# A change to a kernel

A Trainium2 kernel in raw Bass. Each change is traced through the code before it is run; then its result is given, and at the end why.

## The inputs

The reference program's inputs, by name, type and shape:

~~~text
x: float32 [8, 512, 256]
ctx_1024: float32 [8, 512, 256]
L0_attn_Wq: float32 [256, 256]
L0_attn_bq: float32 [256]
L0_attn_Wk: float32 [256, 256]
L0_attn_bk: float32 [256]
L0_attn_Wv: float32 [256, 256]
L0_attn_bv: float32 [256]
L0_attn_Wp: float32 [256, 256]
L0_attn_bp: float32 [256]
L0_xattn_W_Q: float32 [16, 256, 64]
L0_xattn_W_K: float32 [16, 256, 64]
L0_xattn_W_V: float32 [16, 256, 64]
L0_xattn_W_O: float32 [16, 64, 256]
L0_xattn_b_Q: float32 [16, 64]
L0_xattn_b_K: float32 [16, 64]
L0_xattn_b_V: float32 [16, 64]
L0_xattn_b_O: float32 [256]
L0_ffn_Wg: float32 [8, 256]
L0_ffn_W1: float32 [8, 512, 256]
L0_ffn_b1: float32 [8, 512]
L0_ffn_W2: float32 [8, 512, 256]
L0_ffn_b2: float32 [8, 512]
L0_ffn_W3: float32 [8, 256, 512]
L0_ffn_b3: float32 [8, 256]
~~~

## The kernel

This version passes the check below. Parts that the changes do not touch are left out, as marked.

~~~python
from contextlib import ExitStack
import numpy as np
import concourse.bass as bass
from concourse import mybir
F32 = mybir.dt.float32
BF16 = mybir.dt.bfloat16
FP8 = mybir.dt.float8e4
U32 = mybir.dt.uint32
I32 = mybir.dt.int32
ALU = mybir.AluOpType
ACT = mybir.ActivationFunctionType
AX_X = mybir.AxisListType.X
P = 128
NB, SEQ, DIM = 8, 512, 256
TOK = NB * SEQ
TT = SEQ // P
DC = DIM // P
LIN_D = 16
HEADS, HD = 16, 64
PAIRS = HEADS // 2
INNER = HEADS * HD
STEPS = PAIRS * TT
NE, FF, TOPK = 8, 512, 2
FC = FF // P
ROWTILES = TOK // P
MOE_TILES = TOK * TOPK // P + NE - 1
LIST_COLS = MOE_TILES + 2
DUMP = TOK * TOPK
EPS = 1e-5
FAR = 1e30
C_IDENT, C_CAUSAL, C_TRI, C_BLOCK, C_IOTA, C_LANE = 0, P, 2 * P, 3 * P, 4 * P, 5 * P
C_COLS = 5 * P + 8
# ... lines 33 to 43 left out
    t[:, C_LANE + 3] = 2 * np.arange(P) + 2
    t[:, C_LANE + 4] = -0.5
    t[:, C_LANE + 5] = -0.5
    t[:, C_LANE + 6] = -0.5
    t[:, C_LANE + 7] = -0.5
    return t
def at(i, per, k):
    return i * per + k
def decoder_kernel(nc, x, xT, cT, Wq, Wk, Wv, Wp, bq, bk, bv, bp, WQ, WK, WV, WO, bQ, bK, bV, bO,
                   WgT, W1T, b1, W2T, b2, W3T, b3, consts, out):
    x2_d = nc.dram_tensor("x2_rows", (TOK, DIM), F32, kind="Internal").ap()
    y_d = nc.dram_tensor("expert_rows", (DUMP + P, DIM), F32, kind="Internal").ap()
    with ExitStack() as ctx:
        def sb(name, shape, dt=F32):
            return ctx.enter_context(nc.sbuf_tensor(name, shape, dt))
        def sem(name):
            return ctx.enter_context(nc.semaphore(name))
        PS = ctx.enter_context(nc.psum_tensor("PS", [P, 8, 512], F32))
        cst = sb("cst", [P, C_COLS])
        ident = cst[:, C_IDENT:C_IDENT + P]
        ident_b = sb("ident_b", [P, P], BF16)
        causal_b = sb("causal_b", [P, P], BF16)
# ... lines 66 to 69 left out
        w1_sb = sb("w1_sb", [P, NE * DC * FF])
        ARENA = 40 * 1024
        arena = sb("arena", [P, ARENA])
        used = [0, 0]
        def view(stage, *shape, dt=F32):
            n = int(np.prod(shape)) * (4 if dt in (F32, U32, I32) else 2 if dt == BF16 else 1) // 4
            a = used[stage]
            used[stage] += n
            assert used[stage] <= ARENA, used
            v = arena[:, a:a + n]
            if dt != F32:
                v = v.bitcast(dt)
            if len(shape) > 1:
                names = "abc"[:len(shape)]
                v = v.rearrange(f"p ({' '.join(names)}) -> p {' '.join(names)}",
                                **dict(zip(names[1:], shape[1:])))
            return v
# ... lines 87 to 102 left out
        x1q_s = view(0, TT, DIM, dt=FP8)
        x1qT_s = view(0, DC, SEQ, dt=BF16)
        stats, mv, rstd = view(0, TT, 8), view(0, TT, 2), view(0, TT)
        QT, KT = view(0, 2, SEQ), view(0, 2, SEQ)
        V_s = view(0, 2, TT, P)
        ZT = view(0, PAIRS, SEQ)
        prob, pnorm = view(0, 2, 2, SEQ), view(0, 2, 2, SEQ)
        smin, ssum, sinv = view(0, 2, 2), view(0, 2, 2), view(0, 2, 2)
        PT = [view(0, TT, SEQ) for _ in range(4)]
        used[0] -= 4 * TT * SEQ
        kv_s = view(0, TT, 2 * DIM)
        ek_s, rk_s = view(0, TT, DIM), view(0, TT, DIM)
        eq_s, rq_s = view(0, DC, SEQ), view(0, DC, SEQ)
        qe_s, qm_s = view(0, DC, SEQ), view(0, DC, SEQ)
        x2T_s = rk_s.rearrange("p a b -> p (a b)").rearrange("p (a b) -> p a b", a=DC)
        stage_w = [prob.rearrange("p a b c -> p (a b c)"), pnorm.rearrange("p a b c -> p (a b c)")]
        w2_sb = view(1, NE * DC * FF)
        w3_sb = view(1, NE * FC * DIM)
        b1_b, b2_b, b3_b = view(1, NE * FF), view(1, NE * FF), view(1, NE * DIM)
        mark = used[1]
        top = view(1, ROWTILES, NE)
        topi = view(1, ROWTILES, NE, dt=U32)
# ... lines 125 to 128 left out
        before = view(1, ROWTILES, NE)
# ... lines 130 to 146 left out
        xgT = sb("xgT", [P, 2, DIM])
# ... lines 148 to 161 left out
        p_xt, p_proj, p_s, p_t, p_z = sem("x1qT_mm"), sem("proj_mm"), sem("score_mm"), sem("probT_mm"), sem("z_mm")
        p_y2, p_x2t, p_lg = sem("attn_out_mm"), sem("x2T_mm"), sem("logit_mm")
        a_q, a_k, a_m, a_xt, a_kq = sem("q_exp_relu"), sem("k_exp_relu"), sem("kTvW_sb"), sem("x1qT_sb"), sem("KQ_sb")
        a_e, a_t, a_x2t = sem("exp_done"), sem("probT0_sb"), sem("x2T_sb")
# ... lines 166 to 168 left out
        d_min, d_inv, d_t, d_v, d_z, d_x2, d_lg = sem("row_min"), sem("row_inv"), sem("probT1_sb"), sem("V_sb"), sem("Z_sb"), sem("x2_rows_sb"), sem("logits_sb")
        g_ca, g_cq, g_res, g_ve, g_rs, g_n, g_res2 = sem("ctx_added"), sem("ctx_rounded"), sem("x_plus_bias"), sem("var_eps"), sem("rstd"), sem("prob_normed"), sem("x1_plus_bias")
# ... lines 171 to 174 left out
        m_xt, m_xs, m_g, m_v, m_ht, m_o = sem("xgT_mm"), sem("xgT_sb"), sem("g_mm"), sem("v_mm"), sem("hT_mm"), sem("o_mm")
        m_gb, m_vb, m_si_, m_h, m_hs, m_yo = sem("g_bias"), sem("v_bias"), sem("silu"), sem("h_sb"), sem("hT_sb"), sem("yo_sb")
        c_mix, c_pre, c_st, c_mv, c_ve, c_rs, c_o = sem("mix_half"), sem("mix_pre"), sem("mix_stats"), sem("mix_mv"), sem("mix_ve"), sem("mix_rstd"), sem("mix_out")
        s_passed = sem("waits_passed")
        def wait_alone(eng, semaphore, value):
            eng.wait_ge(semaphore, value)
            eng.sem_inc(s_passed, 1)
        def tile(u, k):
            return u * 2 + k, u + k // 2, k % 2
        block = ctx.enter_context(nc.Block())
        ds = bass.ds
        N_WRAW = 12
        raw_w = [(w, wt, k, n) for w, wt in ((WQ, wQ), (WK, wK), (WV, wV)) for k in range(DC) for n in range(2)]
        @block.sync
        def _(sp):
            sp.dma_start(cst[:, :], consts).then_inc(s_const, 16)
            def load_batch(i):
                sp.dma_start(xT_s, xT[:, ds(i * SEQ, SEQ)].rearrange("(c p) t -> p c t", p=P)).then_inc(s_xT, 16)
                sp.dma_start(cT_s, cT[:, ds(i * SEQ, SEQ)].rearrange("(c p) t -> p c t", p=P)).then_inc(s_cT, 16)
                sp.dma_start(xr_s, x[ds(i * SEQ, SEQ), :].rearrange("(a p) d -> p a d", p=P)).then_inc(s_xr, 16)
            for w, dst in ((Wq, wq), (Wk, wk), (Wv, wv), (Wp, wp)):
                sp.dma_start(dst, w.rearrange("(c p) n -> p c n", p=P)).then_inc(s_wlin, 16)
            sp.dma_start(bq_c, bq.rearrange("(c p) -> p c", p=P), allow_slow_non_contiguous=True).then_inc(s_wlin, 16)
            sp.dma_start(bkv_b[:, 0:DIM], bk.partition_broadcast(P)).then_inc(s_wlin, 16)
            sp.dma_start(bkv_b[:, DIM:2 * DIM], bv.partition_broadcast(P)).then_inc(s_wlin, 16)
# ... lines 200 to 214 left out
            def store_x2(i):
                sp.wait_ge(d_x2, at(i, TT, TT))
                sp.dma_start(x2_d[ds(i * SEQ, SEQ), :].rearrange("(a p) d -> p a d", p=P), x2_s).then_inc(s_x2out, 16)
# ... lines 218 to 234 left out
            sp.dma_start(b3_b, b3.partition_broadcast(P)).then_inc(s_w23, 16)
            sp.wait_ge(m_out[0], 16 * ((MOE_TILES + 1) // 2))
            sp.wait_ge(m_out[1], 16 * (MOE_TILES // 2))
            def load_mix(i, h):
                sp.dma_start(yy[:, h], y_d[ds(i * SEQ * TOPK, SEQ * TOPK), :]
                             .rearrange("(a p j) d -> p a (j d)", p=P, j=TOPK)).then_inc(c_in[h], 16)
                sp.dma_start(xx[:, h], x2_d[ds(i * SEQ, SEQ), :].rearrange("(a p) d -> p a d", p=P)).then_inc(c_in[h], 16)
            load_mix(0, 0)
            load_mix(1, 1)
            for i in range(NB):
                sp.wait_ge(c_o, TT * (i + 1))
                sp.dma_start(out[i * SEQ:(i + 1) * SEQ, :].rearrange("(a p) d -> p a d", p=P), oo[:, i % 2]).then_inc(s_out[i % 2], 16)
                if i + 2 < NB:
                    load_mix(i + 2, i % 2)
# ... lines 249 to 251 left out
        def _(pe):
            mm = nc.tensor.matmul
            def linear_attention(i):
# ... lines 255 to 287 left out
                last.then_inc(p_xt, 1)
            def proj_k(i, p):
                if p == 0:
                    pe.wait_ge(g_cq, at(i, 1, 1))
                else:
                    pe.wait_ge(d_v, at(i, PAIRS, p))
                for k in range(DC):
                    last = mm(PS[:, 7, :], wK[:, k, p * P:(p + 1) * P], cq_s[:, k, :], start=k == 0, stop=k == DC - 1)
                last.then_inc(p_proj, 1)
            def proj_q(i, p):
                pe.wait_ge(a_kq, at(i, 2 * PAIRS, 2 * p + 1))
                if p == 0:
                    pe.wait_ge(a_xt, at(i, 1, 1))
                for k in range(DC):
                    last = mm(PS[:, 7, :], wQ[:, k, p * P:(p + 1) * P], x1qT_s[:, k, :], start=k == 0, stop=k == DC - 1)
                last.then_inc(p_proj, 1)
            def proj_v(i, p):
                pe.wait_ge(a_kq, at(i, 2 * PAIRS, 2 * p + 2))
                for t in range(TT):
                    for k in range(DC):
                        last = mm(PS[:, 7, t * P:(t + 1) * P], cq_s[:, k, t * P:(t + 1) * P], wV[:, k, p * P:(p + 1) * P],
                                  start=k == 0, stop=k == DC - 1)
                last.then_inc(p_proj, 1)
            def scores(i, s):
                p, t = divmod(s, TT)
                n = (t + 1) * P
                if t == 0:
                    pe.wait_ge(a_kq, at(i, 2 * PAIRS, 2 * p + 2))
                if s >= 2:
                    pe.wait_ge(a_e, at(i, 2 * STEPS, 2 * (s - 1)))
                for e in range(2):
                    bank = 2 * (s % 2) + e
                    mm(PS[:, bank, 0:n], QT[e * HD:(e + 1) * HD, p % 2, t * P:(t + 1) * P], KT[e * HD:(e + 1) * HD, p % 2, 0:n],
                       start=True, stop=False)
                    last = mm(PS[:, bank, n - P:n], ident_b[:, :], causal_b[:, :], start=False, stop=True)
                last.then_inc(p_s, 1)
            def transposes(i, s):
                p, t = divmod(s, TT)
                pe.wait_ge(g_n, at(i, STEPS, s + 1))
                if s >= 1:
                    pe.wait_ge(a_t, at(i, STEPS, s))
                    pe.wait_ge(d_t, at(i, STEPS, s))
                for e in range(2):
                    for j in range(t + 1):
                        last = nc.tensor.transpose(PS[:, 4 + e, j * P:(j + 1) * P], pnorm[:, s % 2, e, j * P:(j + 1) * P], ident)
                last.then_inc(p_t, 1)
            def weighted(i, p):
                pe.wait_ge(a_t, at(i, STEPS, TT * (p + 1)))
                pe.wait_ge(d_t, at(i, STEPS, TT * (p + 1)))
                pe.wait_ge(d_v, at(i, PAIRS, p + 1))
                if p >= 1:
                    pe.wait_ge(d_z, at(i, PAIRS, p))
                for j in range(TT):
                    for e in range(2):
                        last = mm(PS[e * HD:(e + 1) * HD, 6, j * P:SEQ], V_s[:, p % 2, j, e * HD:(e + 1) * HD],
                                  PT[2 * (p % 2) + e][:, j, j * P:SEQ], start=j == 0, stop=j == TT - 1)
                last.then_inc(p_z, 1)
            def attention(i):
                proj_k(i, 0)
                proj_q(i, 0)
                proj_v(i, 0)
                scores(i, 0)
                scores(i, 1)
                for s in range(STEPS):
                    p, t = divmod(s, TT)
                    if s + 2 < STEPS:
                        scores(i, s + 2)
                    transposes(i, s)
                    if p + 1 < PAIRS and t < 3:
                        (proj_k, proj_q, proj_v)[t](i, p + 1)
                    if t == 0 and p >= 1:
                        weighted(i, p - 1)
                weighted(i, PAIRS - 1)
            def attention_output(i):
                pe.wait_ge(d_z, at(i, PAIRS, PAIRS))
                for t in range(TT):
                    for p in range(PAIRS):
                        last = mm(PS[:, t // 2, (t % 2) * DIM:(t % 2 + 1) * DIM], ZT[:, p, t * P:(t + 1) * P], wO[:, p, :],
                                  start=p == 0, stop=p == PAIRS - 1)
                    last.then_inc(p_y2, 1)
                pe.wait_ge(d_x2, at(i, TT, TT))
                for k in range(DC):
                    for t in range(TT):
                        last = nc.tensor.transpose(PS[:, 2 + k, t * P:(t + 1) * P], x2_s[:, t, k * P:(k + 1) * P], ident)
                last.then_inc(p_x2t, 1)
                pe.wait_ge(a_x2t, at(i, 1, 1))
                for t in range(TT):
                    for k in range(DC):
                        last = mm(PS[:, 4, t * NE:(t + 1) * NE], x2T_s[:, k, t * P:(t + 1) * P], wg[:, k, :],
                                  start=k == 0, stop=k == DC - 1)
                last.then_inc(p_lg, 1)
                pe.wait_ge(d_lg, at(i, 1, 1))
# ... lines 380 to 389 left out
            mm(PS[:, 0, 0:ROWTILES * NE], tri_b[:, :], both_b, start=True, stop=True)
            mm(PS[:, 1, 0:ROWTILES * NE], ones_b[:, :], both_b, start=True, stop=True).then_inc(r_pre, 1)
            for n in range(ROWTILES * TOPK):
                pe.wait_ge(r_hot, n + 2)
                mm(PS[:, 2, 0:2 * LIST_COLS], lane_hot[:, n % 2, :], code_hot[:, n % 2, :],
                   start=n == 0, stop=n == ROWTILES * TOPK - 1).then_inc(r_list, 1)
            def expert_of(s):
                return pe.value_load(expert[0:1, ds(s, 1)], min_val=0, max_val=NE - 1)
            def tokensT(s, nth, h):
                pe.wait_ge(m_in[h], at(nth, 16, 16))
                for k in range(DC):
                    last = nc.tensor.transpose(PS[:, 0, k * P:(k + 1) * P], xg[:, h, k * P:(k + 1) * P], ident)
                last.then_inc(m_xt, 1)
            def up(s, nth, h):
                e = expert_of(s)
                pe.wait_ge(m_xs, at(s, 1, 1))
                for bank, w, done in ((1 + h, w1_sb, m_g), (3 + h, w2_sb, m_v)):
                    for k in range(DC):
                        last = mm(PS[:, bank, :], xgT[:, h, k * P:(k + 1) * P], w[:, ds(e * (DC * FF) + k * FF, FF)],
                                  start=k == 0, stop=k == DC - 1)
                    last.then_inc(done, 1)
            def down(s, nth, h):
                e = expert_of(s)
                pe.wait_ge(m_h, at(s, 1, 1))
                for f in range(FC):
                    last = nc.tensor.transpose(PS[:, 5, f * P:(f + 1) * P], h_s[:, h, f * P:(f + 1) * P], ident)
                last.then_inc(m_ht, 1)
                pe.wait_ge(m_hs, at(s, 1, 1))
                for f in range(FC):
                    last = mm(PS[:, 6, 0:DIM], hT_s[:, f * P:(f + 1) * P], w3_sb[:, ds(e * (FC * DIM) + f * DIM, DIM)],
                              start=f == 0, stop=f == FC - 1)
                last.then_inc(m_o, 1)
            pe.wait_ge(r_tab, 1)
            pe.wait_ge(s_w1, 16)
            pe.wait_ge(s_w23, 16 * 5)
            tokensT(*tile(0, 0))
            up(*tile(0, 0))
            tokensT(*tile(0, 1))
            with pe.Fori(0, (MOE_TILES - 1) // 2) as u:
                for k in (1, 2):
                    up(*tile(u, k))
                    down(*tile(u, k - 1))
                    tokensT(*tile(u, k + 1))
            pe.wait_ge(m_yo, MOE_TILES - 1)
            down(*tile(0, MOE_TILES - 1))
        @block.scalar
        def _(act):
            A = nc.scalar.activation
            def linear_attention(i):
                for m in range(DC):
                    act.wait_ge(p_q, at(i, DC, m + 1))
                    A(eq_s[:, m, :], PS[:, m, :], ACT.Exp, bias=bq_c[:, m:m + 1])
                    A(rq_s[:, m, :], PS[:, m, :], ACT.Relu, bias=bq_c[:, m:m + 1]).then_inc(a_q, 1)
                for t in range(TT):
                    act.wait_ge(d_kv, at(i, TT, t + 1))
                    A(ek_s[:, t, :], kv_s[:, t, 0:DIM], ACT.Exp)
                    A(rk_s[:, t, :], kv_s[:, t, 0:DIM], ACT.Relu).then_inc(a_k, 1)
                act.wait_ge(p_m, at(i, 1, 1))
                A(m_s.rearrange("p a b -> p (a b)"), PS[:, 7, :], ACT.Copy).then_inc(a_m, 1)
            def proj(i, p, which):
                act.wait_ge(p_proj, at(i, 3 * PAIRS, 3 * p + which + 1))
                if which == 0:
                    A(KT[:, p % 2, :], PS[:, 7, :], ACT.Identity, bias=bK_c[:, p:p + 1]).then_inc(a_kq, 1)
                else:
                    A(QT[:, p % 2, :], PS[:, 7, :], ACT.Identity, bias=nbQ[:, p:p + 1], scale=-1.0 / HD ** 0.5).then_inc(a_kq, 1)
            def exps(i, s):
                n = (s % TT + 1) * P
                act.wait_ge(d_min, at(i, STEPS, s + 1))
                for e in range(2):
                    A(prob[:, s % 2, e, 0:n], PS[:, 2 * (s % 2) + e, 0:n], ACT.Exp, bias=smin[:, s % 2, e:e + 1], scale=-1.0,
                      accum_out=ssum[:, s % 2, e:e + 1]).then_inc(a_e, 1)
            def attention(i):
                proj(i, 0, 0)
                act.wait_ge(p_xt, at(i, 1, 1))
                A(x1qT_s, PS[:, 2:4, :], ACT.Copy).then_inc(a_xt, 1)
                proj(i, 0, 1)
                exps(i, 0)
                exps(i, 1)
                for s in range(STEPS):
                    p, t = divmod(s, TT)
                    act.wait_ge(p_t, at(i, STEPS, s + 1))
                    A(PT[2 * (p % 2)][:, 0:t + 1, t * P:(t + 1) * P],
                      PS[:, 4, 0:(t + 1) * P].rearrange("p (a b) -> p a b", b=P), ACT.Copy).then_inc(a_t, 1)
                    if s + 2 < STEPS:
                        exps(i, s + 2)
                    if p + 1 < PAIRS and t < 2:
                        proj(i, p + 1, t)
                act.wait_ge(p_x2t, at(i, 1, 1))
                A(x2T_s, PS[:, 2:4, :], ACT.Copy).then_inc(a_x2t, 1)
            act.wait_ge(s_wlin, 16 * 8)
            act.wait_ge(s_wo, 16 * 6)
            A(nbQ, bQ_c, ACT.Copy, scale=-1.0 / HD ** 0.5).then_inc(s_cb, 1)
            act.wait_ge(s_cb, 4)
            with act.Fori(0, NB) as i:
                linear_attention(i)
                attention(i)
            act.wait_ge(r_d, 3)
            A(gates[:, 1, :], choice[:, 0, :], ACT.Exp).then_inc(r_e, 1)
            def silu(s, nth, h):
                act.wait_ge(m_gb, at(s, 1, 1))
                A(silu_s[:, h, :], g_s[:, h, :], ACT.Silu).then_inc(m_si_, 1)
            def hidden(s, nth, h):
                act.wait_ge(m_ht, at(s, 1, 1))
                A(hT_s, PS[:, 5, :], ACT.Copy).then_inc(m_hs, 1)
            silu(*tile(0, 0))
            with act.Fori(0, (MOE_TILES - 1) // 2) as u:
                for k in (1, 2):
                    silu(*tile(u, k))
                    hidden(*tile(u, k - 1))
            hidden(*tile(0, MOE_TILES - 1))
        @block.vector
        def _(ve):
            V = nc.vector
            def layer_stats(n0, pre, st, mvt, done_pre, done_st, done_mv):
                for t in range(TT):
                    ve.wait_ge(done_pre, n0 + t + 1)
                    V.bn_stats(st[:, t, 0:6], pre[:, t, :]).then_inc(done_st, 1)
                for t in range(TT):
                    wait_alone(ve, done_st, n0 + t + 1)
                    V.bn_aggr(mvt[:, t, :], st[:, t, 0:6]).then_inc(done_mv, 1)
            def linear_attention(i):
# ... lines 511 to 513 left out
                for t in range(TT):
                    ve.wait_ge(a_k, at(i, TT, t + 1))
                    V.scalar_tensor_tensor(k_s[:, t, :], ek_s[:, t, :], 1.0, rk_s[:, t, :], ALU.min, ALU.add).then_inc(d_kf, 1)
                ve.wait_ge(a_q, at(i, DC, DC))
                V.scalar_tensor_tensor(q_s, eq_s, 1.0, rq_s, ALU.min, ALU.add).then_inc(d_qf, 1)
                ve.wait_ge(p_bd, at(i, 1, 1))
                V.tensor_tensor(bd_s, PS[:, 6, 0:DIM].rearrange("p (a b) -> p a b", b=P),
                                cst[:, C_BLOCK:C_BLOCK + P].unsqueeze(1).to_broadcast([P, DC, P]), ALU.mult).then_inc(d_bd, 1)
                ve.wait_ge(s_cT, at(i, 16, 16))
                V.tensor_scalar(qe_s.bitcast(U32), cT_s.bitcast(U32), 0x7F800000, None, ALU.bitwise_and).then_inc(d_ce, 1)
                ve.wait_ge(d_ce, at(i, 1, 1))
                V.tensor_scalar(qm_s, qe_s, 2.0 ** -6, 1.5 * 2.0 ** 20, ALU.max, ALU.mult).then_inc(d_cm, 1)
                ve.wait_ge(g_res, at(i, 1, 1))
                for t in range(TT):
# ... lines 528 to 532 left out
                for t in range(TT):
                    V.tensor_scalar(x1q_s[:, t, :], pre_s[:, t, :], mv[:, t, 0:1], rstd[:, t:t + 1], ALU.subtract, ALU.mult,
                                    saturate=False).then_inc(d_xq, 1)
                for t in range(TT):
                    V.tensor_scalar(x1_s[:, t, :], pre_s[:, t, :], mv[:, t, 0:1], rstd[:, t:t + 1], ALU.subtract, ALU.mult)\
                     .then_inc(d_x1, 1)
            def proj_v(i, p):
                ve.wait_ge(p_proj, at(i, 3 * PAIRS, 3 * p + 3))
                V.tensor_tensor(V_s[:, p % 2], PS[:, 7, :].rearrange("p (a b) -> p a b", b=P),
                                bV_b[:, p * P:(p + 1) * P].unsqueeze(1).to_broadcast([P, TT, P]), ALU.add).then_inc(d_v, 1)
            def row_min(i, s):
                n = (s % TT + 1) * P
                ve.wait_ge(p_s, at(i, STEPS, s + 1))
                V.tensor_reduce(smin[:, s % 2, :], PS[:, 2 * (s % 2):2 * (s % 2) + 2, 0:n], AX_X, ALU.min).then_inc(d_min, 1)
            def row_inv(i, s):
                ve.wait_ge(a_e, at(i, 2 * STEPS, 2 * s + 2))
                V.reciprocal(sinv[:, s % 2, :], ssum[:, s % 2, :]).then_inc(d_inv, 1)
            def z_rows(i, p):
                ve.wait_ge(p_z, at(i, PAIRS, p + 1))
                V.tensor_copy(ZT[:, p, :], PS[:, 6, :]).then_inc(d_z, 1)
            def attention(i):
                proj_v(i, 0)
                row_min(i, 0)
                row_min(i, 1)
                row_inv(i, 0)
                for s in range(STEPS):
                    p, t = divmod(s, TT)
                    if s + 1 < STEPS:
                        row_inv(i, s + 1)
                    if s + 2 < STEPS:
                        row_min(i, s + 2)
                    ve.wait_ge(p_t, at(i, STEPS, s + 1))
                    V.tensor_copy(PT[2 * (p % 2) + 1][:, 0:t + 1, t * P:(t + 1) * P],
                                  PS[:, 5, 0:(t + 1) * P].rearrange("p (a b) -> p a b", b=P)).then_inc(d_t, 1)
                    if p + 1 < PAIRS and t == 2:
                        proj_v(i, p + 1)
                    if t == 0 and p >= 1:
                        z_rows(i, p - 1)
                z_rows(i, PAIRS - 1)
            def attention_output(i):
                ve.wait_ge(g_res2, at(i, 1, 1))
                for t in range(TT):
                    ve.wait_ge(p_y2, at(i, TT, t // 2 * 2 + 2))
                    V.tensor_tensor(x1_s[:, t, :], PS[:, t // 2, (t % 2) * DIM:(t % 2 + 1) * DIM], res_s[:, t, :],
                                    ALU.add).then_inc(d_pre, 1)
                layer_stats(at(i, 2 * TT, TT), x1_s, stats, mv, d_pre, d_st, d_mv)
                ve.wait_ge(g_rs, at(i, 2, 2))
                wait_alone(ve, s_x2out, at(i, 16, 16))
                for t in range(TT):
                    V.tensor_scalar(x2_s[:, t, :], x1_s[:, t, :], mv[:, t, 0:1], rstd[:, t:t + 1], ALU.subtract, ALU.mult)\
                     .then_inc(d_x2, 1)
                ve.wait_ge(p_lg, at(i, 1, 1))
                V.tensor_copy(logits[:, ds(i * TT, TT), :], PS[:, 4, 0:TT * NE].rearrange("p (a b) -> p a b", b=NE))\
                 .then_inc(d_lg, 1)
            ve.wait_ge(s_const, 16)
            V.tensor_copy(ident_b[:, :], ident)
            V.tensor_copy(causal_b[:, :], cst[:, C_CAUSAL:C_CAUSAL + P]).then_inc(s_cb, 1)
            V.memset(ones_b[:, :], 1.0).then_inc(s_cb, 1)
            V.tensor_copy(tri_b[:, :], cst[:, C_TRI:C_TRI + P]).then_inc(s_cb, 1)
# ... lines 592 to 614 left out
            def done(ins):
                ins.then_inc(r_d, 1)
                step[0] += 1
                ve.wait_ge(r_d, step[0])
# ... lines 619 to 678 left out
            for n in range(ROWTILES * TOPK):
# ... lines 680 to 686 left out
                V.tensor_scalar(code_hot[:, n % 2, LIST_COLS:], cst[:, C_IOTA:C_IOTA + LIST_COLS], tile_f[:, col:col + 1],
                                float(t), ALU.is_equal, ALU.mult).then_inc(r_hot, 1)
            ve.wait_ge(r_list, ROWTILES * TOPK)
            done(V.tensor_copy(hi_s, PS[:, 2, LIST_COLS:2 * LIST_COLS]))
# ... lines 691 to 698 left out
            V.tensor_copy(hi_s, expert_f).then_inc(r_tab, 1)
            def expert_of(s):
                return ve.value_load(expert[0:1, ds(s, 1)], min_val=0, max_val=NE - 1)
            def tokensT(s, nth, h):
                ve.wait_ge(m_xt, at(s, 1, 1))
                V.tensor_copy(xgT[:, h, :], PS[:, 0, 0:DIM]).then_inc(m_xs, 1)
            def gated(s, nth, h):
                e = expert_of(s)
                ve.wait_ge(m_g, at(s, 1, 1))
                V.tensor_tensor(g_s[:, h, :], PS[:, 1 + h, :], b1_b[:, ds(e * FF, FF)], ALU.add).then_inc(m_gb, 1)
                ve.wait_ge(m_v, at(s, 1, 1))
                V.tensor_tensor(v_s[:, h, :], PS[:, 3 + h, :], b2_b[:, ds(e * FF, FF)], ALU.add).then_inc(m_vb, 1)
                ve.wait_ge(m_si_, at(s, 1, 1))
                ve.wait_ge(m_vb, at(s, 1, 1))
                V.tensor_tensor(h_s[:, h, :], silu_s[:, h, :], v_s[:, h, :], ALU.mult).then_inc(m_h, 1)
            def rows_out(s, nth, h, wait=True):
                e = expert_of(s)
                ve.wait_ge(m_o, at(s, 1, 1))
                if wait:
                    ve.wait_ge(m_out[h], nth * 16)
                V.tensor_tensor(yo[:, h, :], PS[:, 6, 0:DIM], b3_b[:, ds(e * DIM, DIM)], ALU.add).then_inc(m_yo, 1)
            ve.wait_ge(s_w23, 16 * 5)
            tokensT(*tile(0, 0))
            gated(*tile(0, 0))
            tokensT(*tile(0, 1))
            for k in (1, 2):
                gated(*tile(0, k))
                rows_out(*tile(0, k - 1), wait=False)
                tokensT(*tile(0, k + 1))
            with ve.Fori(1, (MOE_TILES - 1) // 2) as u:
                for k in (1, 2):
                    gated(*tile(u, k))
                    rows_out(*tile(u, k - 1))
                    tokensT(*tile(u, k + 1))
            rows_out(*tile(0, MOE_TILES - 1))
            for i in range(NB):
                h = i % 2
                ve.wait_ge(c_in[h], 32 * (i // 2 + 1))
                for t in range(TT):
                    V.scalar_tensor_tensor(zz[:, h, t, :], yy[:, h, t, 0:DIM], gates[:, 0, i * TT + t:i * TT + t + 1], xx[:, h, t, :],
                                           ALU.mult, ALU.add).then_inc(c_mix, 1)
                for t in range(TT):
                    ve.wait_ge(c_mix, i * TT + t + 1)
                    V.scalar_tensor_tensor(xx[:, h, t, :], yy[:, h, t, DIM:2 * DIM], gates[:, 1, i * TT + t:i * TT + t + 1],
                                           zz[:, h, t, :], ALU.mult, ALU.add).then_inc(c_pre, 1)
                layer_stats(i * TT, xx[:, h], stats4, mv4, c_pre, c_st, c_mv)
                ve.wait_ge(c_rs, i + 1)
# ... lines 746 to 751 left out
        def _(po):
            G = nc.gpsimd
            half = cst[:, C_LANE + 4:C_LANE + 8]
            def rsqrt(out_, mvt, ve_sem, n, done):
                G.tensor_scalar(out_, mvt[:, :, 1], EPS, 1.0, ALU.add, ALU.mult).then_inc(ve_sem, 1)
                wait_alone(po, ve_sem, n)
                G.tensor_tensor(out_, out_, half, ALU.pow).then_inc(done, 1)
            po.wait_ge(s_const, 16)
            po.wait_ge(s_wlin, 16 * 8)
            po.wait_ge(s_wo, 16 * 6)
            with po.Fori(0, NB) as i:
                po.wait_ge(s_xr, at(i, 16, 16))
                G.tensor_tensor(res_s, xr_s, bp_b.unsqueeze(1).to_broadcast([P, TT, DIM]), ALU.add).then_inc(g_res, 1)
                po.wait_ge(d_cm, at(i, 1, 1))
                G.tensor_tensor(qe_s, cT_s, qm_s, ALU.add).then_inc(g_ca, 1)
                po.wait_ge(g_ca, at(i, 1, 1))
                G.tensor_tensor(cq_s, qe_s, qm_s, ALU.subtract).then_inc(g_cq, 1)
                wait_alone(po, d_mv, at(i, 2 * TT, TT))
                rsqrt(rstd, mv, g_ve, at(i, 2, 1), g_rs)
                for s in range(STEPS):
                    n = (s % TT + 1) * P
                    wait_alone(po, d_inv, at(i, STEPS, s + 1))
                    for e in range(2):
                        last = G.tensor_scalar(pnorm[:, s % 2, e, 0:n], prob[:, s % 2, e, 0:n], sinv[:, s % 2, e:e + 1], 1.0,
                                               ALU.mult, ALU.mult)
                    last.then_inc(g_n, 1)
                    if s == 1:
                        po.wait_ge(d_x1, at(i, TT, TT))
                        G.tensor_tensor(res_s, x1_s, bO_b.unsqueeze(1).to_broadcast([P, TT, DIM]), ALU.add).then_inc(g_res2, 1)
                wait_alone(po, d_mv, at(i, 2 * TT, 2 * TT))
                rsqrt(rstd, mv, g_ve, at(i, 2, 2), g_rs)
            def gather(s, nth, h):
                G.tensor_copy(g_idx[:, h:h + 1], gather_l[:, ds(s, 1)]).then_inc(m_gi, 1)
                wait_alone(po, m_gi, at(s, 1, 1))
                G.indirect_dma_start(out=xg[:, h, :], out_offset=None, in_=x2_d,
                                     in_offset=bass.IndirectOffsetOnAxis(ap=g_idx[:, h:h + 1], axis=0)).then_inc(m_in[h], 16)
            def scatter(s, nth, h, first=False, second=False):
                if not (first or second):
                    po.wait_ge(m_out[h], nth * 16)
                G.tensor_copy(s_idx[:, h:h + 1], scatter_l[:, ds(s, 1)]).then_inc(m_si, 1)
                po.wait_ge(m_si, at(s, 1, 1))
                if not first:
                    po.wait_ge(m_out[1 - h], (nth + h) * 16)
                wait_alone(po, m_yo, at(s, 1, 1))
                G.indirect_dma_start(out=y_d, out_offset=bass.IndirectOffsetOnAxis(ap=s_idx[:, h:h + 1], axis=0),
                                     in_=yo[:, h, :], in_offset=None).then_inc(m_out[h], 16)
            def transposed(s, nth, h):
                po.wait_ge(m_xt, at(s, 1, 1))
            po.wait_ge(r_tab, 1)
            po.wait_ge(s_x2out, 16 * (NB + 1))
            gather(*tile(0, 0))
            gather(*tile(0, 1))
# ... lines 804 to 814 left out
            scatter(*tile(0, MOE_TILES - 1))
            po.wait_ge(m_in[0], 16 * ((LIST_COLS + 1) // 2))
            po.wait_ge(m_in[1], 16 * (LIST_COLS // 2))
            for i in range(NB):
                po.wait_ge(c_mv, TT * (i + 1))
                rsqrt(rstd4, mv4, c_ve, i + 1, c_rs)
_IN = ["x", "xT", "cT", "Wq", "Wk", "Wv", "Wp", "bq", "bk", "bv", "bp", "WQ", "WK", "WV", "WO", "bQ", "bK", "bV", "bO",
       "WgT", "W1T", "b1", "W2T", "b2", "W3T", "b3", "consts"]
def kernel(x, ctx_1024, L0_attn_Wq, L0_attn_bq, L0_attn_Wk, L0_attn_bk, L0_attn_Wv, L0_attn_bv, L0_attn_Wp, L0_attn_bp,
# ... lines 824 to 829 left out
    def cols(w):
        return np.asarray(w).transpose(1, 0, 2).reshape(DIM, INNER)
    arrays = dict(
        x=x.reshape(TOK, DIM), xT=x.reshape(TOK, DIM).T, cT=ctx_1024.reshape(TOK, DIM).T,
        Wq=L0_attn_Wq, Wk=L0_attn_Wk, Wv=L0_attn_Wv, Wp=L0_attn_Wp, bq=L0_attn_bq, bk=L0_attn_bk, bv=L0_attn_bv, bp=L0_attn_bp,
        WQ=cols(L0_xattn_W_Q), WK=cols(L0_xattn_W_K), WV=cols(L0_xattn_W_V), WO=np.asarray(L0_xattn_W_O).reshape(INNER, DIM),
# ... lines 836 to 842 left out
    args = {n: nc.dram_tensor(f"in_{n}", a.shape, mybir.dt.from_np(a.dtype), kind="ExternalInput").ap() for n, a in arrays.items()}
    out = nc.dram_tensor("out_rows", (TOK, DIM), F32, kind="ExternalOutput").ap()
# ... lines 845 to 848 left out
~~~

## The check

Each version is built for the chip and then run in the instruction-level simulator with its race detector on. The run must end, and the outputs must be finite and agree with the reference within bounds. A version can fail by a data race, a semaphore race, a deadlock, NaN or inf, wrong values, a read of memory that it has not written, or a refusal by the build. The simulator fills memory that was never written with NaN and refuses most reads of bytes that still belong to an earlier tile.

## Change 1, to the kernel above

~~~diff
--- before.py
+++ after.py
@@ -19,7 +19,8 @@
 HEADS, HD = 16, 64
 PAIRS = HEADS // 2
 INNER = HEADS * HD
-STEPS = PAIRS * TT
+UNITS = HEADS * TT
+ORDER = (3, 0, 2, 1)
 NE, FF, TOPK = 8, 512, 2
 FC = FF // P
 ROWTILES = TOK // P
@@ -47,6 +48,8 @@
     t[:, C_LANE + 6] = -0.5
     t[:, C_LANE + 7] = -0.5
     return t
+def unit(u):
+    return u // (2 * TT), ORDER[u // 2 % TT], u % 2
 def at(i, per, k):
     return i * per + k
 def decoder_kernel(nc, x, xT, cT, Wq, Wk, Wv, Wp, bq, bk, bv, bp, WQ, WK, WV, WO, bQ, bK, bV, bO,
@@ -106,8 +109,8 @@
         QT, KT = view(0, 2, SEQ), view(0, 2, SEQ)
         V_s = view(0, 2, TT, P)
         ZT = view(0, PAIRS, SEQ)
-        prob, pnorm = view(0, 2, 2, SEQ), view(0, 2, 2, SEQ)
-        smin, ssum, sinv = view(0, 2, 2), view(0, 2, 2), view(0, 2, 2)
+        prob, pnorm = view(0, 4, SEQ), view(0, 4, SEQ)
+        smin, ssum, sinv = view(0, 4), view(0, 4), view(0, 4)
         PT = [view(0, TT, SEQ) for _ in range(4)]
         used[0] -= 4 * TT * SEQ
         kv_s = view(0, TT, 2 * DIM)
@@ -115,7 +118,7 @@
         eq_s, rq_s = view(0, DC, SEQ), view(0, DC, SEQ)
         qe_s, qm_s = view(0, DC, SEQ), view(0, DC, SEQ)
         x2T_s = rk_s.rearrange("p a b -> p (a b)").rearrange("p (a b) -> p a b", a=DC)
-        stage_w = [prob.rearrange("p a b c -> p (a b c)"), pnorm.rearrange("p a b c -> p (a b c)")]
+        stage_w = [prob.rearrange("p a b -> p (a b)"), pnorm.rearrange("p a b -> p (a b)")]
         w2_sb = view(1, NE * DC * FF)
         w3_sb = view(1, NE * FC * DIM)
         b1_b, b2_b, b3_b = view(1, NE * FF), view(1, NE * FF), view(1, NE * DIM)
@@ -308,32 +311,28 @@
                         last = mm(PS[:, 7, t * P:(t + 1) * P], cq_s[:, k, t * P:(t + 1) * P], wV[:, k, p * P:(p + 1) * P],
                                   start=k == 0, stop=k == DC - 1)
                 last.then_inc(p_proj, 1)
-            def scores(i, s):
-                p, t = divmod(s, TT)
+            def scores(i, u):
+                p, t, e = unit(u)
                 n = (t + 1) * P
-                if t == 0:
+                if u % (2 * TT) == 0:
                     pe.wait_ge(a_kq, at(i, 2 * PAIRS, 2 * p + 2))
-                if s >= 2:
-                    pe.wait_ge(a_e, at(i, 2 * STEPS, 2 * (s - 1)))
-                for e in range(2):
-                    bank = 2 * (s % 2) + e
-                    mm(PS[:, bank, 0:n], QT[e * HD:(e + 1) * HD, p % 2, t * P:(t + 1) * P], KT[e * HD:(e + 1) * HD, p % 2, 0:n],
-                       start=True, stop=False)
-                    last = mm(PS[:, bank, n - P:n], ident_b[:, :], causal_b[:, :], start=False, stop=True)
-                last.then_inc(p_s, 1)
-            def transposes(i, s):
-                p, t = divmod(s, TT)
-                pe.wait_ge(g_n, at(i, STEPS, s + 1))
-                if s >= 1:
-                    pe.wait_ge(a_t, at(i, STEPS, s))
-                    pe.wait_ge(d_t, at(i, STEPS, s))
-                for e in range(2):
-                    for j in range(t + 1):
-                        last = nc.tensor.transpose(PS[:, 4 + e, j * P:(j + 1) * P], pnorm[:, s % 2, e, j * P:(j + 1) * P], ident)
+                if u >= 4:
+                    pe.wait_ge(a_e, at(i, UNITS, u - 3))
+                bank = u % 4
+                mm(PS[:, bank, 0:n], QT[e * HD:(e + 1) * HD, p % 2, t * P:(t + 1) * P], KT[e * HD:(e + 1) * HD, p % 2, 0:n],
+                   start=True, stop=False)
+                mm(PS[:, bank, n - P:n], ident_b[:, :], causal_b[:, :], start=False, stop=True).then_inc(p_s, 1)
+            def transposes(i, u):
+                p, t, e = unit(u)
+                pe.wait_ge(g_n, at(i, UNITS, u + 1))
+                if u >= 2:
+                    pe.wait_ge((a_t, d_t)[e], at(i, UNITS // 2, u // 2))
+                for j in range(t + 1):
+                    last = nc.tensor.transpose(PS[:, 4 + e, j * P:(j + 1) * P], pnorm[:, u % 4, j * P:(j + 1) * P], ident)
                 last.then_inc(p_t, 1)
             def weighted(i, p):
-                pe.wait_ge(a_t, at(i, STEPS, TT * (p + 1)))
-                pe.wait_ge(d_t, at(i, STEPS, TT * (p + 1)))
+                pe.wait_ge(a_t, at(i, UNITS // 2, TT * (p + 1)))
+                pe.wait_ge(d_t, at(i, UNITS // 2, TT * (p + 1)))
                 pe.wait_ge(d_v, at(i, PAIRS, p + 1))
                 if p >= 1:
                     pe.wait_ge(d_z, at(i, PAIRS, p))
@@ -346,16 +345,16 @@
                 proj_k(i, 0)
                 proj_q(i, 0)
                 proj_v(i, 0)
-                scores(i, 0)
-                scores(i, 1)
-                for s in range(STEPS):
-                    p, t = divmod(s, TT)
-                    if s + 2 < STEPS:
-                        scores(i, s + 2)
-                    transposes(i, s)
-                    if p + 1 < PAIRS and t < 3:
-                        (proj_k, proj_q, proj_v)[t](i, p + 1)
-                    if t == 0 and p >= 1:
+                for u in range(4):
+                    scores(i, u)
+                for u in range(UNITS):
+                    p, n = divmod(u, 2 * TT)
+                    if u + 4 < UNITS:
+                        scores(i, u + 4)
+                    transposes(i, u)
+                    if p + 1 < PAIRS and n in (0, 1, 2):
+                        (proj_k, proj_q, proj_v)[n](i, p + 1)
+                    if n == 1 and p >= 1:
                         weighted(i, p - 1)
                 weighted(i, PAIRS - 1)
             def attention_output(i):
@@ -400,20 +399,24 @@
                 for k in range(DC):
                     last = nc.tensor.transpose(PS[:, 0, k * P:(k + 1) * P], xg[:, h, k * P:(k + 1) * P], ident)
                 last.then_inc(m_xt, 1)
-            def up(s, nth, h):
+            def up(s, h, bank, w, done):
                 e = expert_of(s)
+                for k in range(DC):
+                    last = mm(PS[:, bank + h, :], xgT[:, h, k * P:(k + 1) * P], w[:, ds(e * (DC * FF) + k * FF, FF)],
+                              start=k == 0, stop=k == DC - 1)
+                last.then_inc(done, 1)
+            def up_g(s, nth, h):
                 pe.wait_ge(m_xs, at(s, 1, 1))
-                for bank, w, done in ((1 + h, w1_sb, m_g), (3 + h, w2_sb, m_v)):
-                    for k in range(DC):
-                        last = mm(PS[:, bank, :], xgT[:, h, k * P:(k + 1) * P], w[:, ds(e * (DC * FF) + k * FF, FF)],
-                                  start=k == 0, stop=k == DC - 1)
-                    last.then_inc(done, 1)
-            def down(s, nth, h):
-                e = expert_of(s)
+                up(s, h, 1, w1_sb, m_g)
+            def up_v(s, nth, h):
+                up(s, h, 3, w2_sb, m_v)
+            def hiddenT(s, nth, h):
                 pe.wait_ge(m_h, at(s, 1, 1))
                 for f in range(FC):
                     last = nc.tensor.transpose(PS[:, 5, f * P:(f + 1) * P], h_s[:, h, f * P:(f + 1) * P], ident)
                 last.then_inc(m_ht, 1)
+            def down(s, nth, h):
+                e = expert_of(s)
                 pe.wait_ge(m_hs, at(s, 1, 1))
                 for f in range(FC):
                     last = mm(PS[:, 6, 0:DIM], hT_s[:, f * P:(f + 1) * P], w3_sb[:, ds(e * (FC * DIM) + f * DIM, DIM)],
@@ -423,13 +426,18 @@
             pe.wait_ge(s_w1, 16)
             pe.wait_ge(s_w23, 16 * 5)
             tokensT(*tile(0, 0))
-            up(*tile(0, 0))
+            up_g(*tile(0, 0))
             tokensT(*tile(0, 1))
+            up_v(*tile(0, 0))
             with pe.Fori(0, (MOE_TILES - 1) // 2) as u:
                 for k in (1, 2):
-                    up(*tile(u, k))
+                    up_g(*tile(u, k))
+                    hiddenT(*tile(u, k - 1))
+                    tokensT(*tile(u, k + 1))
+                    up_v(*tile(u, k))
+                    pe.wait_ge(m_xs, at(tile(u, k + 1)[0], 1, 1))
                     down(*tile(u, k - 1))
-                    tokensT(*tile(u, k + 1))
+            hiddenT(*tile(0, MOE_TILES - 1))
             pe.wait_ge(m_yo, MOE_TILES - 1)
             down(*tile(0, MOE_TILES - 1))
         @block.scalar
@@ -452,28 +460,29 @@
                     A(KT[:, p % 2, :], PS[:, 7, :], ACT.Identity, bias=bK_c[:, p:p + 1]).then_inc(a_kq, 1)
                 else:
                     A(QT[:, p % 2, :], PS[:, 7, :], ACT.Identity, bias=nbQ[:, p:p + 1], scale=-1.0 / HD ** 0.5).then_inc(a_kq, 1)
-            def exps(i, s):
-                n = (s % TT + 1) * P
-                act.wait_ge(d_min, at(i, STEPS, s + 1))
-                for e in range(2):
-                    A(prob[:, s % 2, e, 0:n], PS[:, 2 * (s % 2) + e, 0:n], ACT.Exp, bias=smin[:, s % 2, e:e + 1], scale=-1.0,
-                      accum_out=ssum[:, s % 2, e:e + 1]).then_inc(a_e, 1)
+            def exps(i, u):
+                n = (unit(u)[1] + 1) * P
+                act.wait_ge(d_min, at(i, UNITS, u + 1))
+                A(prob[:, u % 4, 0:n], PS[:, u % 4, 0:n], ACT.Exp, bias=smin[:, u % 4:u % 4 + 1], scale=-1.0,
+                  accum_out=ssum[:, u % 4:u % 4 + 1]).then_inc(a_e, 1)
             def attention(i):
                 proj(i, 0, 0)
                 act.wait_ge(p_xt, at(i, 1, 1))
                 A(x1qT_s, PS[:, 2:4, :], ACT.Copy).then_inc(a_xt, 1)
                 proj(i, 0, 1)
-                exps(i, 0)
-                exps(i, 1)
-                for s in range(STEPS):
-                    p, t = divmod(s, TT)
-                    act.wait_ge(p_t, at(i, STEPS, s + 1))
-                    A(PT[2 * (p % 2)][:, 0:t + 1, t * P:(t + 1) * P],
-                      PS[:, 4, 0:(t + 1) * P].rearrange("p (a b) -> p a b", b=P), ACT.Copy).then_inc(a_t, 1)
-                    if s + 2 < STEPS:
-                        exps(i, s + 2)
-                    if p + 1 < PAIRS and t < 2:
-                        proj(i, p + 1, t)
+                for u in range(4):
+                    exps(i, u)
+                for u in range(UNITS):
+                    p, t, e = unit(u)
+                    n = u % (2 * TT)
+                    if e == 0:
+                        act.wait_ge(p_t, at(i, UNITS, u + 1))
+                        A(PT[2 * (p % 2)][:, 0:t + 1, t * P:(t + 1) * P],
+                          PS[:, 4, 0:(t + 1) * P].rearrange("p (a b) -> p a b", b=P), ACT.Copy).then_inc(a_t, 1)
+                    if u + 4 < UNITS:
+                        exps(i, u + 4)
+                    if p + 1 < PAIRS and n in (0, 1):
+                        proj(i, p + 1, n)
                 act.wait_ge(p_x2t, at(i, 1, 1))
                 A(x2T_s, PS[:, 2:4, :], ACT.Copy).then_inc(a_x2t, 1)
             act.wait_ge(s_wlin, 16 * 8)
@@ -494,8 +503,8 @@
             silu(*tile(0, 0))
             with act.Fori(0, (MOE_TILES - 1) // 2) as u:
                 for k in (1, 2):
+                    hidden(*tile(u, k - 1))
                     silu(*tile(u, k))
-                    hidden(*tile(u, k - 1))
             hidden(*tile(0, MOE_TILES - 1))
         @block.vector
         def _(ve):
@@ -540,33 +549,35 @@
                 ve.wait_ge(p_proj, at(i, 3 * PAIRS, 3 * p + 3))
                 V.tensor_tensor(V_s[:, p % 2], PS[:, 7, :].rearrange("p (a b) -> p a b", b=P),
                                 bV_b[:, p * P:(p + 1) * P].unsqueeze(1).to_broadcast([P, TT, P]), ALU.add).then_inc(d_v, 1)
-            def row_min(i, s):
-                n = (s % TT + 1) * P
-                ve.wait_ge(p_s, at(i, STEPS, s + 1))
-                V.tensor_reduce(smin[:, s % 2, :], PS[:, 2 * (s % 2):2 * (s % 2) + 2, 0:n], AX_X, ALU.min).then_inc(d_min, 1)
-            def row_inv(i, s):
-                ve.wait_ge(a_e, at(i, 2 * STEPS, 2 * s + 2))
-                V.reciprocal(sinv[:, s % 2, :], ssum[:, s % 2, :]).then_inc(d_inv, 1)
+            def row_min(i, u):
+                n = (unit(u)[1] + 1) * P
+                ve.wait_ge(p_s, at(i, UNITS, u + 1))
+                V.tensor_reduce(smin[:, u % 4:u % 4 + 1], PS[:, u % 4, 0:n], AX_X, ALU.min).then_inc(d_min, 1)
+            def row_inv(i, u):
+                ve.wait_ge(a_e, at(i, UNITS, u + 1))
+                V.reciprocal(sinv[:, u % 4:u % 4 + 1], ssum[:, u % 4:u % 4 + 1]).then_inc(d_inv, 1)
             def z_rows(i, p):
                 ve.wait_ge(p_z, at(i, PAIRS, p + 1))
                 V.tensor_copy(ZT[:, p, :], PS[:, 6, :]).then_inc(d_z, 1)
             def attention(i):
                 proj_v(i, 0)
-                row_min(i, 0)
-                row_min(i, 1)
+                for u in range(4):
+                    row_min(i, u)
                 row_inv(i, 0)
-                for s in range(STEPS):
-                    p, t = divmod(s, TT)
-                    if s + 1 < STEPS:
-                        row_inv(i, s + 1)
-                    if s + 2 < STEPS:
-                        row_min(i, s + 2)
-                    ve.wait_ge(p_t, at(i, STEPS, s + 1))
-                    V.tensor_copy(PT[2 * (p % 2) + 1][:, 0:t + 1, t * P:(t + 1) * P],
-                                  PS[:, 5, 0:(t + 1) * P].rearrange("p (a b) -> p a b", b=P)).then_inc(d_t, 1)
-                    if p + 1 < PAIRS and t == 2:
+                for u in range(UNITS):
+                    p, t, e = unit(u)
+                    n = u % (2 * TT)
+                    if u + 1 < UNITS:
+                        row_inv(i, u + 1)
+                    if u + 4 < UNITS:
+                        row_min(i, u + 4)
+                    if e == 1:
+                        ve.wait_ge(p_t, at(i, UNITS, u + 1))
+                        V.tensor_copy(PT[2 * (p % 2) + 1][:, 0:t + 1, t * P:(t + 1) * P],
+                                      PS[:, 5, 0:(t + 1) * P].rearrange("p (a b) -> p a b", b=P)).then_inc(d_t, 1)
+                    if p + 1 < PAIRS and n == 2:
                         proj_v(i, p + 1)
-                    if t == 0 and p >= 1:
+                    if n == 1 and p >= 1:
                         z_rows(i, p - 1)
                 z_rows(i, PAIRS - 1)
             def attention_output(i):
@@ -702,10 +713,12 @@
             def tokensT(s, nth, h):
                 ve.wait_ge(m_xt, at(s, 1, 1))
                 V.tensor_copy(xgT[:, h, :], PS[:, 0, 0:DIM]).then_inc(m_xs, 1)
-            def gated(s, nth, h):
+            def gate_bias(s, nth, h):
                 e = expert_of(s)
                 ve.wait_ge(m_g, at(s, 1, 1))
                 V.tensor_tensor(g_s[:, h, :], PS[:, 1 + h, :], b1_b[:, ds(e * FF, FF)], ALU.add).then_inc(m_gb, 1)
+            def gated(s, nth, h):
+                e = expert_of(s)
                 ve.wait_ge(m_v, at(s, 1, 1))
                 V.tensor_tensor(v_s[:, h, :], PS[:, 3 + h, :], b2_b[:, ds(e * FF, FF)], ALU.add).then_inc(m_vb, 1)
                 ve.wait_ge(m_si_, at(s, 1, 1))
@@ -719,17 +732,20 @@
                 V.tensor_tensor(yo[:, h, :], PS[:, 6, 0:DIM], b3_b[:, ds(e * DIM, DIM)], ALU.add).then_inc(m_yo, 1)
             ve.wait_ge(s_w23, 16 * 5)
             tokensT(*tile(0, 0))
+            gate_bias(*tile(0, 0))
+            tokensT(*tile(0, 1))
             gated(*tile(0, 0))
-            tokensT(*tile(0, 1))
             for k in (1, 2):
+                gate_bias(*tile(0, k))
+                tokensT(*tile(0, k + 1))
                 gated(*tile(0, k))
                 rows_out(*tile(0, k - 1), wait=False)
-                tokensT(*tile(0, k + 1))
             with ve.Fori(1, (MOE_TILES - 1) // 2) as u:
                 for k in (1, 2):
+                    gate_bias(*tile(u, k))
+                    tokensT(*tile(u, k + 1))
                     gated(*tile(u, k))
                     rows_out(*tile(u, k - 1))
-                    tokensT(*tile(u, k + 1))
             rows_out(*tile(0, MOE_TILES - 1))
             for i in range(NB):
                 h = i % 2
@@ -768,14 +784,12 @@
                 G.tensor_tensor(cq_s, qe_s, qm_s, ALU.subtract).then_inc(g_cq, 1)
                 wait_alone(po, d_mv, at(i, 2 * TT, TT))
                 rsqrt(rstd, mv, g_ve, at(i, 2, 1), g_rs)
-                for s in range(STEPS):
-                    n = (s % TT + 1) * P
-                    wait_alone(po, d_inv, at(i, STEPS, s + 1))
-                    for e in range(2):
-                        last = G.tensor_scalar(pnorm[:, s % 2, e, 0:n], prob[:, s % 2, e, 0:n], sinv[:, s % 2, e:e + 1], 1.0,
-                                               ALU.mult, ALU.mult)
-                    last.then_inc(g_n, 1)
-                    if s == 1:
+                for u in range(UNITS):
+                    n = (unit(u)[1] + 1) * P
+                    wait_alone(po, d_inv, at(i, UNITS, u + 1))
+                    G.tensor_scalar(pnorm[:, u % 4, 0:n], prob[:, u % 4, 0:n], sinv[:, u % 4:u % 4 + 1], 1.0,
+                                    ALU.mult, ALU.mult).then_inc(g_n, 1)
+                    if u == 3:
                         po.wait_ge(d_x1, at(i, TT, TT))
                         G.tensor_tensor(res_s, x1_s, bO_b.unsqueeze(1).to_broadcast([P, TT, DIM]), ALU.add).then_inc(g_res2, 1)
                 wait_alone(po, d_mv, at(i, 2 * TT, 2 * TT))
~~~

### Trace

1. The hunks, in order.
   - Constants: `STEPS` goes; `UNITS` = 64 (16 × 4... HEADS × TT) and `ORDER` arrive. `unit(u)` maps u to (pair, t, head).
   - Views: `prob`, `pnorm` become 4 slots; `smin`, `ssum`, `sinv` become 4 columns; `stage_w` is reshaped.
   - PE attention: `scores` uses banks u % 4, `transposes` uses bank 4 + e; `weighted`, loop and projections are re-placed.
   - PE experts: `up` is split into `up_g`/`up_v`, `down` into `hiddenT`/`down`, with a new wait on `m_xs`.
   - ACT: `exps` per unit, PT copy only for e == 0, `silu`/`hidden` swapped.
   - DVE: `row_min`, `row_inv` per unit, PT copy only for e == 1, `gate_bias` split from `gated`.
   - Pool: `pnorm` per unit, the residual add at u == 3.

2. Views. `view(0, 2, 2, SEQ)` and `view(0, 4, SEQ)` are both 2048 words; `view(0, 2, 2)` and `view(0, 4)` are both 4 words. The arena sum is unchanged, and `stage_w` still gives 2048 columns. All slices are used with matching rank.

3. Counts. Per batch, `p_s`, `a_e`, `d_min`, `d_inv`, `g_n` and `p_t` each rise by 64. `a_t` rises only for e == 0 and `d_t` only for e == 1: 32 each, matching `UNITS // 2`. `weighted(p)` waits for 4(p + 1) on both, which is right. Across batches `at` multiplies by these same periods.

4. Score banks. `scores(u)` overwrites bank u % 4 after `a_e` ≥ u − 3, so `exps(u-4)` is complete. `exps(u-4)` itself waited for `row_min(u-4)`. Units 2 and 3 use banks 2 and 3, which held the x1q transposes: unit 0 waits for `a_kq` 2, and that activation follows the copy waited by `a_xt` on the PE through `proj_q`. Closed.

5. Transpose banks. At u = 2, bank 4 waits for `a_t` ≥ 1; at u = 3, bank 5 waits for `d_t` ≥ 1; at u = 63, bank 5 waits for `d_t` ≥ 31. Each is the count of earlier copies from that bank. ACT reads bank 4 while PE may write bank 5, which are separate banks.

6. `pnorm`. Pool unit 5 overwrites the slot that `transposes(1)` reads. It waits for `d_inv` ≥ 6, from `row_inv(5)` in DVE trip 4. DVE trip 1 has already passed `p_t` ≥ 2. For even unit 4, `row_inv(4)` lies in trip 3, again after `p_t` ≥ 2. The order holds through DVE.

7. `smin`, `ssum`, `sinv`. `row_min(5)` waits for `p_s` 6, and `scores(5)` waited for `a_e` ≥ 2, so `exps(1)` has read `smin[1]`. `exps(5)` overwrites `ssum[1]` after `d_min` 6, which follows `row_inv(1)` on DVE. `row_inv(5)` overwrites `sinv[1]` after `p_t` 2, hence after Pool's `g_n` 2. All three are ordered.

8. `prob` is the remaining ring. Does anything make ACT's `exps(u+4)` follow Pool's read of `prob[:, u % 4]`? For even u, ACT waits `p_t` ≥ u + 1 before it, and `transposes(u)` waited `g_n` ≥ u + 1. For odd u the test `if e == 0:` skips that wait. Take u = 1.
   - ACT trip 0: `p_t` ≥ 1, copy, `exps(4)`, then `proj(i, 1, 0)` waiting for the fourth `p_proj`.
   - ACT trip 1: no `p_t` wait; `exps(5)` waits only for `d_min` ≥ 6, then writes `prob[:, 1]`.
   - The `d_min` comes from `row_min(5)` in DVE trip 1, placed before that trip's `p_t` ≥ 2 wait. Earlier DVE work reaches `row_inv(2)`, which waits for `a_e` 3.
   - `row_min(5)` needs `p_s` 6. PE trip 1 issues `scores(5)` before `transposes(1)`; it waits for `a_e` ≥ 2, and PE has previously waited only for `g_n` ≥ 1.
   - `proj_k(i, 1)` waits for `d_v`, nothing from Pool.

   Pool's `G.tensor_scalar(pnorm[:, 1, ...], prob[:, 1, 0:n], ...)` is released by `d_inv` 2 and signalled by `g_n` 2. None of the chain reaches `g_n` 2. The read and the overwrite are on different engines with no semaphore path.

9. Is this limited to one place? A middle trip, u = 33: `exps(37)` follows `p_t` 33 and `d_min` 38, whose chain gives `g_n` 33, not 34. Last case u = 59: `exps(63)` likewise lacks `g_n` 60. In the old order each step waited for `p_t` of the step whose slot was reused, so both heads were covered. The byte ranges overlap: unit 1 has t = 3 (n = 512), unit 5 has t = 2 (n = 384), so 384 columns are shared.

10. PT, QT, KT, V. PT of pair p is reused at u = 8(p + 2), after `p_t` from a PE point beyond `weighted(p)`; the Trainium skill states that matmuls complete in program order. QT and KT are rewritten after PE has passed the last scores of pair p − 1. V for p + 1 comes at n = 2, after `weighted(p-1)` at n = 1. The new `ORDER` only permutes the four t copies; all are complete before `weighted`.

11. Progress in attention. ACT's `proj` at n = 0 and 1 needs PE work placed after `transposes` of the same trip; those need Pool units whose `exps` were issued earlier. `scores(8)` at trip 4 needs `a_kq` 4, produced in ACT trip 1. No cycle appears.

12. Experts. Bank 6 is rewritten by `down(k-1)` after `m_xs` of tile k + 1, which on DVE follows `rows_out(k-2)`. Bank 5 and `hT_s` are ordered by `m_hs` and by PE order. `silu(k)` follows `hidden(k-1)`, thus `m_h` of k − 1, so its slot has been read. Bank 0 is freed by the `m_xs` wait in `up_g(k)`. `xgT` slot reuse at k + 1 follows `up_v(k-1)`. The first trips advance: `silu(0)`, `gated(0)`, `hiddenT(0)`, `hidden(0)`, `silu(1)`. Pool's loop lines are left out and are not judged.

13. Left-out parts of constants, `kernel` and `linear_attention` do not touch the path in step 8. The finding is an unordered write-after-read on `prob` for odd units, first met in batch 0 between Pool unit 1 and `exps(5)`. No build fault or cycle precedes it. A value error would need Pool to be late on the actual schedule, while the race detector needs only the missing order. The forecast is a data race.

Verdict before the run: it fails with a data race (chance of passing: 5 in 100).

### Result

The version failed with a data race.

~~~text
RaceCondition: Single-core race (core 0)
WRITE(arena) without proper synchronization with prior op READ(arena) which is Pool instruction #12, but this WRITE is only synchronized with Pool instructions through #11.
Prior Instruction I-4074 :  PL TensorScalarPtr out=[dt.float32@arena_set+30294:[[40960, 128], [1, 512]]] in=[dt.float32@arena_set+28246:[[40960, 128], [1, 512]], dt.float32@arena_set+31839:[[40960, 128], [1, 1]], 1] op0=AluOpType.mult reverse0=False op1=AluOpType.mult reverse1=False apply_transpose=False is_tensor_scalar_addr=False is_scalar_tensor_tensor=False is_tensor_tensor_scan=False negate_second_output=False  update:S[prob_normed]++1
Current Instruction I-1796 : ACT Activation wait:S[row_min]>=R[Activation_tmp_1793] out=[dt.float32@arena_set+28246:[[40960, 128], [1, 384]], dt.float32@arena_set+31835:[[40960, 128], [1, 1]]] in=[dt.float32@PS_set+512:[[4096, 128], [1, 384]], dt.float32@arena_set+31831:[[40960, 128], [1, 1]], -1, 0] func=ActivationFunctionType.Exp  update:S[exp_done]++1
~~~

## Trying a fix

Step 8 found this. The Pool read at 28246, 512 columns, is unit 1's `prob[:, 1, 0:n]`, signalled by `prob_normed`; the ACT write there, 384 columns wide, is `exps(5)`, which waits only on `row_min`. The `p_t` wait must also run for `e == 1`.

~~~diff
--- before.py
+++ after.py
@@ -476,6 +476,6 @@
                     p, t, e = unit(u)
                     n = u % (2 * TT)
+                    act.wait_ge(p_t, at(i, UNITS, u + 1))
                     if e == 0:
-                        act.wait_ge(p_t, at(i, UNITS, u + 1))
                         A(PT[2 * (p % 2)][:, 0:t + 1, t * P:(t + 1) * P],
                           PS[:, 4, 0:(t + 1) * P].rearrange("p (a b) -> p a b", b=P), ACT.Copy).then_inc(a_t, 1)
~~~

Every `exps(u + 4)` now follows `p_t` u + 1, hence `transposes(u)` and `g_n` u + 1, so Pool has read the slot. For odd u the new wait needs `exps(u)` and the copy of unit u - 2, both from earlier trips, and `scores(u + 4)` needs only `a_e` u + 1. No cycle appears. No count or space changes. The remaining risk is a second fault further on, in the reordered expert part, whose Pool loop is left out. Chance of passing: 90 in 100.

The patched version passed the check.

The run confirms that the moved wait orders the odd units' reads and that no deadlock follows in the simulator; no chip ran it. The fault is cured with more order than needed: `g_n` u + 1 would do, because only Pool reads `prob`, while `p_t` also puts `exps(u + 4)` after `transposes(u)` for odd u. "both from earlier trips" is false at the start: `exps(1)` and `exps(3)` precede the loop, and unit 1 needs no copy.

## Why change 1 failed

A slot may be overwritten only once its last reader on each other engine is known to be complete. The message applies that rule, and the Trainium skill's overview states its ground: engines run independently, and unsynchronised access to the same memory is a real hazard. Before the change, ACT waited for `p_t` ≥ s + 1 in every step before `exps(i, s + 2)`, so both heads were covered. A chip is exposed too if Pool runs late; not run.

The trace in hindsight. The forecast was right, and by the real cause. Steps 8 and 9 decided it and hold. Step 12 left Pool's unprinted loop unjudged. The failing run stops at the race, but the patched version keeps the same expert order and passes, which settles the progress questions of steps 11 and 12 for the simulator.

To carry over. When a step covering two slots is split into units and a wait is kept for only one parity, check for every reused slot that the writer's remaining waits still imply the completion of its last reader on each other engine.
